# A change to a kernel

A Trainium2 kernel in raw Bass. Each change is traced through the code before it is run; then its result is given, and at the end why.

## The reference

~~~python
import numpy as np
import jax
import jax.numpy as jnp
def _softmax(x, axis=-1):
    return jax.nn.softmax(x, axis=axis)
def _gelu(x):
    return jax.nn.gelu(x, approximate=True)
def _silu(x):
    return jax.nn.silu(x)
def _sigmoid(x):
    return jax.nn.sigmoid(x)
def _layernorm(x, axis=-1, eps=1e-05):
    m = jnp.mean(x, axis=axis, keepdims=True)
    v = jnp.var(x, axis=axis, keepdims=True)
    return (x - m) / jnp.sqrt(v + eps)
def _scatter_add(tgt, idx, src, axis=0):
    return tgt.at[idx].add(src)
def _segment_sum(src, seg, n):
    return jax.ops.segment_sum(src, seg, n)
kernel_name = 'mk_gnn_resnorm_d2_gnn_r16_6e7d3a'
def setup_inputs(seed: int=0):
    np.random.seed(seed)
    _w = jnp.asarray
    def _rec_inputs():
        import jax
        import jax.numpy as jnp
        _gk = jax.random.key(seed)
        x = -0.0006008 + 1.001 * jax.random.normal(jax.random.fold_in(_gk, 1), (6250, 256), jnp.float32)
        src = jax.random.randint(jax.random.fold_in(_gk, 2), (100000,), 0, 6250, jnp.int32)
        dst = jnp.minimum((6250 * jax.random.uniform(jax.random.fold_in(_gk, 3), (100000,)) ** 2.0).astype(jnp.int32), 99999)
        _o = jnp.argsort(dst, stable=True)
        src = src[_o]
        dst = dst[_o]
        edge_attr_64 = -9.77346e-05 + 0.999888 * jax.random.normal(jax.random.fold_in(_gk, 12), (100000, 64), jnp.float32)
        return (x, src, dst, edge_attr_64)
    x, src, dst, edge_attr_64 = _rec_inputs()
    def _L0_gnn_setup():
        import jax, jax.numpy as jnp
        import numpy as np
        N_NODES = 625
        N_EDGES = 20000
        D = 256
        key = jax.random.key(seed)
        k1, k2, k3, k4, k5 = jax.random.split(key, 5)
        x = jax.random.normal(k1, (N_NODES, D), dtype=jnp.float32)
        src = jax.random.randint(k2, (N_EDGES,), 0, N_NODES, dtype=jnp.int32)
        dst = jax.random.randint(k3, (N_EDGES,), 0, N_NODES, dtype=jnp.int32)
        s = 1.0 / np.sqrt(D)
        theta_w = jax.random.uniform(k4, (D, D), jnp.float32, -s, s)
        theta_b = jnp.zeros((D,), jnp.float32)
        phi_w = jax.random.uniform(k5, (D, D), jnp.float32, -s, s)
        phi_b = jnp.zeros((D,), jnp.float32)
        return {'x': x, 'src': src, 'dst': dst, 'theta_w': theta_w, 'theta_b': theta_b, 'phi_w': phi_w, 'phi_b': phi_b}
    _L0_gnn_all = _L0_gnn_setup()
    _L0_gnn_in = {k: v for k, v in _L0_gnn_all.items() if k in ('theta_w', 'theta_b', 'phi_w', 'phi_b')}
    del _L0_gnn_all
    def _L1_gnn_setup():
        import jax, jax.numpy as jnp
        import numpy as np
        N_NODES = 3125
        N_EDGES = 50000
        FEAT = 256
        EDIM = 64
        OUT = 256
        key = jax.random.key(seed)
        ks = jax.random.split(key, 12)
        s_in = 1.0 / np.sqrt(FEAT)
        s_u = 1.0 / np.sqrt(OUT + EDIM)
        s_ro = 1.0 / np.sqrt(OUT)
        return {'x': jax.random.normal(ks[0], (N_NODES, FEAT), jnp.float32), 'he': jax.random.normal(ks[1], (N_EDGES, EDIM), jnp.float32), 'src': jax.random.randint(ks[2], (N_EDGES,), 0, N_NODES, jnp.int32), 'dst': jax.random.randint(ks[3], (N_EDGES,), 0, N_NODES, jnp.int32), 'W_in': jax.random.normal(ks[4], (FEAT, OUT), jnp.float32) * s_in, 'b_in': jnp.zeros((OUT,), jnp.float32), 'W_u0': jax.random.normal(ks[5], (OUT + EDIM, OUT), jnp.float32) * s_u, 'b_u0': jnp.zeros((OUT,), jnp.float32), 'W_u1': jax.random.normal(ks[6], (OUT + EDIM, OUT), jnp.float32) * s_u, 'b_u1': jnp.zeros((OUT,), jnp.float32), 'W_ro': jax.random.normal(ks[7], (OUT, OUT), jnp.float32) * s_ro, 'b_ro': jnp.zeros((OUT,), jnp.float32)}
    _L1_gnn_all = _L1_gnn_setup()
    _L1_gnn_in = {k: v for k, v in _L1_gnn_all.items() if k in ('W_in', 'b_in', 'W_u0', 'b_u0', 'W_u1', 'b_u1', 'W_ro', 'b_ro')}
    del _L1_gnn_all
    return {'x': x, 'src': src, 'dst': dst, 'edge_attr_64': edge_attr_64, 'L0_gnn_theta_w': _L0_gnn_in['theta_w'], 'L0_gnn_theta_b': _L0_gnn_in['theta_b'], 'L0_gnn_phi_w': _L0_gnn_in['phi_w'], 'L0_gnn_phi_b': _L0_gnn_in['phi_b'], 'L1_gnn_W_in': _L1_gnn_in['W_in'], 'L1_gnn_b_in': _L1_gnn_in['b_in'], 'L1_gnn_W_u0': _L1_gnn_in['W_u0'], 'L1_gnn_b_u0': _L1_gnn_in['b_u0'], 'L1_gnn_W_u1': _L1_gnn_in['W_u1'], 'L1_gnn_b_u1': _L1_gnn_in['b_u1'], 'L1_gnn_W_ro': _L1_gnn_in['W_ro'], 'L1_gnn_b_ro': _L1_gnn_in['b_ro']}
def reference(x, src, dst, edge_attr_64, L0_gnn_theta_w, L0_gnn_theta_b, L0_gnn_phi_w, L0_gnn_phi_b, L1_gnn_W_in, L1_gnn_b_in, L1_gnn_W_u0, L1_gnn_b_u0, L1_gnn_W_u1, L1_gnn_b_u1, L1_gnn_W_ro, L1_gnn_b_ro):
    import jax
    import jax.numpy as jnp
    def _L0_gnn_ref(x, src, dst, theta_w, theta_b, phi_w, phi_b):
        import jax, jax.numpy as jnp
        import numpy as np
        N_NODES = 625
        N_EDGES = 20000
        D = 256
        x_src = x[src]
        x_dst = x[dst]
        theta_x = (x_dst - x_src) @ theta_w.T + theta_b
        phi_x = x_src @ phi_w.T + phi_b
        e = jax.nn.relu(theta_x + phi_x)
        out = jax.ops.segment_max(e, dst, num_segments=x.shape[0])
        return jnp.where(jnp.isfinite(out), out, 0.0)
    def _L1_gnn_ref(x, he, src, dst, W_in, b_in, W_u0, b_u0, W_u1, b_u1, W_ro, b_ro):
        import jax, jax.numpy as jnp
        import numpy as np
        N_NODES = 3125
        N_EDGES = 50000
        FEAT = 256
        EDIM = 64
        OUT = 256
        n = x.shape[0]
        hv = x @ W_in + b_in
        deg = jax.ops.segment_sum(jnp.ones_like(dst, jnp.float32), dst, num_segments=n)
        has_in = (deg > 0)[:, None]
        for W, b in ((W_u0, b_u0), (W_u1, b_u1)):
            m = jnp.concatenate([hv[src], he], axis=-1)
            m = jax.nn.relu(m @ W + b)
            msg = jax.ops.segment_max(m, dst, num_segments=n)
            hv = jnp.where(has_in, msg + hv, hv)
        return jax.nn.relu(hv @ W_ro + b_ro)
    x = _layernorm(x + _L0_gnn_ref(x, src, dst, L0_gnn_theta_w, L0_gnn_theta_b, L0_gnn_phi_w, L0_gnn_phi_b), axis=-1)
    x = _layernorm(x + _L1_gnn_ref(x, edge_attr_64, src, dst, L1_gnn_W_in, L1_gnn_b_in, L1_gnn_W_u0, L1_gnn_b_u0, L1_gnn_W_u1, L1_gnn_b_u1, L1_gnn_W_ro, L1_gnn_b_ro), axis=-1)
    return x
_drawn_inputs = setup_inputs
def setup_inputs(seed=0):
    import zlib
    import numpy as np
    out = dict(_drawn_inputs(seed))
    spreads = {'L0_gnn_theta_b': (0.0, 0.1),
     'L0_gnn_phi_b': (0.0, 0.1),
     'L1_gnn_b_in': (0.0, 0.1),
     'L1_gnn_b_u0': (0.0, 0.1),
     'L1_gnn_b_u1': (0.0, 0.338),
     'L1_gnn_b_ro': (0.0, 0.315)}
    factors = {}
    for name, (base, spread) in spreads.items():
        noise = np.random.default_rng([zlib.crc32(name.encode()), seed]).standard_normal(out[name].shape)
        drawn = base * np.exp(spread * noise) if base else spread * noise
        out[name] = jnp.asarray(drawn.astype(out[name].dtype))
    for name, factor in factors.items():
        out[name] = (out[name] * factor).astype(out[name].dtype)
    return out
~~~

## The kernel

This version passes the check below. Parts that the changes do not touch are left out, as marked.

~~~python
import concourse.bass as bass
from concourse import mybir
from concourse.alu_op_type import AluOpType as ALU
from contextlib import ExitStack
P = 128
NODES, EDGES, D, ED = 6250, 100000, 256, 64
KH = D // P
BODY = 16
TURNS = -(-EDGES // (P * BODY))
STEPS = 2 * -(-EDGES // (2 * P))
STRIDE = TURNS * BODY
SLOTS = P * STEPS
GS = 2
GROUPS = STEPS // GS
G, H = 34, 24
SC = 8
SMALL_CHUNKS = 3
CHUNKS = -(-STEPS // SC)
NS = H // SC
HC = 8
HE_CHUNKS = -(-STEPS // HC)
NHE = 4
BANKS = 4
EDGE_BANKS = (3, 6, 6)
TILES = -(-NODES // P)
NPAD = TILES * P
NU = -(-TILES // 2)
ROUNDS = 3
EPS = 1e-5
LOWEST = -3.0e38
FAR = 1 << 20
NONE, SPARE = SLOTS, SLOTS + 1
ROW_BUFS, UNIT_BUFS = 8, 4
XT_FIRST, XT_UNITS = 4, 3
RAW = G
LATE_AT = (360, 720)
LATE = 4
LATE_ROWS = 16
CONV, NEXT0, NEXT1, OUT = range(4)
LATE_TURN = 3
WEIGHTS_AT = (LATE_TURN + 1) * BODY
FIRST_X_CHUNK = 20
assert TURNS == TILES and STRIDE % SC == 0 and H % SC == 0 and G % GS == 0 and STRIDE % HC == 0 and HC % GS == 0 and SC % GS == 0
assert STEPS % GS == 0 and BODY // 2 < STEPS - (TURNS - 1) * BODY <= BODY and GS == 2
def gnn_kernel(nc, a):
    f32, bf16, i32 = mybir.dt.float32, mybir.dt.bfloat16, mybir.dt.int32
    ACT = mybir.ActivationFunctionType
    tables = [nc.dram_tensor(f"table{r}", [NPAD, D], f32, kind="Internal").ap() for r in range(ROUNDS)]
    runs = nc.dram_tensor("runs", [SPARE + P, D], f32, kind="Internal").ap()
    runs_by_part = runs[0:SLOTS, :].rearrange("(p t) f -> p t f", p=P)
    x1T = nc.dram_tensor("x1T", [P, TILES * D], f32, kind="Internal").ap()
    msgT = nc.dram_tensor("msgT", [P, TILES * D], f32, kind="Internal").ap()
    late_src = nc.dram_tensor("late_src", [len(LATE_AT), P * LATE], i32, kind="Internal").ap()
    halves = lambda w: w.rearrange("(h k) o -> k h o", h=KH)
    flat = lambda t: t.rearrange("p k f -> p (k f)")
    ctx = ExitStack()
    with ctx:
        def sb(name, shape, dt=f32):
            return ctx.enter_context(nc.sbuf_tensor(name, shape, dt))
        def sem(name):
            return ctx.enter_context(nc.semaphore(name))
        x_sb = sb("x_sb", [P, TILES, D])
        hv_sb = sb("hv_sb", [P, TILES, D])
        gath = sb("gath", [P, G, D])
        hist = sb("hist", [P, H, D])
        he_sb = sb("he_sb", [P, NHE, HC // 2 * P])
        src_sb = sb("src_sb", [P, STEPS], i32)
        dst_f = sb("dst_f", [P, STEPS + 1])
        lift = sb("lift", [P, STEPS])
# ... lines 70 to 72 left out
        fix_rows = sb("fix_rows", [P, D])
        late_sb = sb("late_sb", [P, LATE, D])
        fix_T = sb("fix_T", [P, KH, P])
        joins_lift = sb("joins_lift", [P, P])
# ... lines 77 to 86 left out
        ones_bf = sb("ones_bf", [P, P], bf16)
        ident = sb("ident", [P, P])
        col_no = sb("col_no", [P, P])
        part_no = sb("part_no", [P, 1])
# ... lines 91 to 106 left out
        eps_col = sb("eps_col", [P, 1])
        scratch = lambda at, n: x_sb[:, at:at + n, :]
        w_phi, w_diff, w_inT, w_n0 = (scratch(2 * n, KH) for n in range(4))
        rest, b_full = scratch(8, 4), scratch(12, 4)
        part = [flat(scratch(16 + 2 * n, 2)).bitcast(bf16).rearrange("p (b f) -> p b f", f=D) for n in range(3)]
        b_add, none_row = x_sb[:, 22, :], x_sb[0:1, 23, :]
        b_in_cols = x_sb[:, 24, :].rearrange("p (h k) -> p h k", h=KH)
        lastrow, lastrow_i = x_sb[:, 25, 0:P], x_sb[:, 26, 0:P].bitcast(i32)
        dst_i = flat(scratch(27, 4))[:, 0:STEPS].bitcast(i32)
        def unit(u):
            return 2 * u, min(2 * u + 2, TILES)
        def slots(ring, first, bufs, u):
            at = first + 2 * (u % bufs)
            lo, hi = unit(u)
            return ring[:, at:at + hi - lo, :]
        xT_tiles = lambda u: hv_sb[:, unit(u)[0]:unit(u)[1], :]
        xT_parts = [(u, u + 1) for u in range(XT_FIRST)]
        xT_parts += [(u, min(u + XT_UNITS, NU)) for u in range(XT_FIRST, NU, XT_UNITS)]
        raw_T = lambda n: back_T[:, n % 2 * 2:n % 2 * 2 + 2, :]
        rows = lambda u: slots(gath, 0, ROW_BUFS, u)
        outs = lambda u: slots(gath, 2 * ROW_BUFS, UNIT_BUFS, u)
        turned = lambda u: slots(hist, 0, UNIT_BUFS, u)
        staged = lambda u: slots(hist, 2 * UNIT_BUFS, UNIT_BUFS, u)
        assert 2 * (ROW_BUFS + UNIT_BUFS) <= G and 4 * UNIT_BUFS <= H
        edge_ps = ctx.enter_context(nc.psum_tensor("edge_ps", [P, max(EDGE_BANKS), 2 * D], f32))
        side_ps = ctx.enter_context(nc.psum_tensor("side_ps", [P, 2, 2 * D], f32))
        wide = lambda u: (unit(u)[1] - unit(u)[0]) * D
        product_ps = lambda u: edge_ps[:, u % BANKS, 0:wide(u)]
        turned_ps = lambda u: edge_ps[:, BANKS + u % 4, 0:wide(u)] if u % 4 < 2 else side_ps[:, u % 4 - 2, 0:wide(u)]
        query_ps = edge_ps[:, BANKS:BANKS + 2, :].rearrange("p b f -> p (b f)")
        back_ps = side_ps[:, 0, 0:D]
        raw_ps = lambda n: side_ps[:, n % 2, :]
        weights_ps = [edge_ps[:, BANKS, :], edge_ps[:, BANKS + 1, :], side_ps[:, 0, :]]
        edge_bank = lambda r, t: edge_ps[:, t // 2 % EDGE_BANKS[r], :]
        join_ps = [edge_ps[:, BANKS + n, 0:D] for n in range(2)]
        cleared = sem("cleared")
        conv_loaded = sem("conv_loaded")
        edges_loaded = sem("edges_loaded")
        bits_loaded = sem("bits_loaded")
        w_loaded = sem("w_loaded")
        x_loaded = sem("x_loaded")
        none_written = sem("none_written")
        consts_made = sem("consts_made")
        setup_step = sem("setup_step")
        weights_mult = sem("weights_mult")
        xT_landed = [sem(f"xT_landed{b}") for b in range(len(xT_parts))]
        first_src = sem("first_src")
        raw_turned = sem("raw_turned")
        raw_out = sem("raw_out")
        staged_written = [sem(f"staged_written{b}") for b in range(UNIT_BUFS)]
        turned_written = [sem(f"turned_written{b}") for b in range(UNIT_BUFS)]
        out_written = [sem(f"out_written{b}") for b in range(UNIT_BUFS)]
        gathered = [sem(f"gathered{q}") for q in range(G // 2)]
        he_loaded = [sem(f"he_loaded{c}") for c in range(NHE)]
        group_summed = sem("group_summed")
        state_done = sem("state_done")
        stored = [sem(f"stored{c}") for c in range(NS)]
        query = sem("query")
        dst_rows = sem("dst_rows")
        back_loaded = [sem(f"back_loaded{b}") for b in range(4)]
        back_product = sem("back_product")
        back_kept = sem("back_kept")
        late_listed = sem("late_listed")
        late_landed = [sem(f"late_landed{n}") for n in range(ROUNDS * len(LATE_AT))]
        fix_turned = sem("fix_turned")
        fix_scanned = sem("fix_scanned")
        fix_back = sem("fix_back")
        fix_read = sem("fix_read")
# ... lines 175 to 183 left out
        turned_out = sem("turned_out")
        product = sem("product")
        product_out = sem("product_out")
        def landed(r, u):
            here = [16 * (hi - lo) for lo, hi in map(unit, range(u % ROW_BUFS, NU, ROW_BUFS))]
            return r * sum(here) + sum(here[:u // ROW_BUFS + 1])
        def pieces(c):
            lo, hi = c * SC, min((c + 1) * SC, STEPS)
            step = GS if c >= CHUNKS - SMALL_CHUNKS else SC
            return [(t, min(t + step, hi)) for t in range(lo, hi, step)]
        def stores(n):
            return sum(len(pieces(m % CHUNKS)) for m in range(n % NS, n + 1, NS))
        def groups_to(s):
            return s // STRIDE * GROUPS + min(s % STRIDE // GS + 1, GROUPS)
        def late_group(t):
            return next((n for n, first in enumerate(LATE_AT) if first <= t < first + LATE), None)
        def by_pool(t):
            return t < STEPS and late_group(t) is None
        def pairs_in_slot(s):
            return sum(by_pool(2 * q % STRIDE) for q in range(s // 2 % (G // 2), s // 2 + 1, G // 2))
        def edge_rows(s):
            n = late_group(s % STRIDE)
            if n is not None:
                return late_sb[:, s % STRIDE - LATE_AT[n]:s % STRIDE - LATE_AT[n] + 2, :]
            return gath[:, s % G:s % G + 2, :]
        def uses(n, u):
            return n * len(range(u % UNIT_BUFS, NU, UNIT_BUFS)) + u // UNIT_BUFS
        def all_written(sems, n):
            return [(sems[b], 16 * uses(n, b)) for b in range(UNIT_BUFS)]
        conv_loads = [(w_theta[:, :, :], halves(a["theta_wT"])), (w_phi, halves(a["phi_wT"]))]
        edge_loads = [
            (src_sb[:, RAW:], a["src"][:, RAW:]), (dst_i, a["dst"]),
        ]
        edge_bits = [
            (next_i[0:P - 1, 0:1], a["dst"][1:P, 0:1]), (next_i[0:P - 1, 1:2], a["dst"][1:P, STEPS - 1:STEPS]),
            (lastrow_i, a["dst_last"].partition_broadcast(P)),
        ]
        weight_loads = [
            (w_inT, halves(a["W_inT"])), (w_n0, halves(a["W_u0"][0:D, :])),
            (w_n1[:, :, :], halves(a["W_u1"][0:D, :])), (w_ro[:, :, :], halves(a["W_ro"])),
            (b_in_col[:, :], a["b_in"].rearrange("(h k) -> k h", h=KH)),
            (rest[:, CONV, :], a["theta_b"].partition_broadcast(P)), (b_add, a["phi_b"].partition_broadcast(P)),
            (rest[:, NEXT0, :], a["b_u0"].partition_broadcast(P)), (rest[:, NEXT1, :], a["b_u1"].partition_broadcast(P)),
# ... lines 227 to 229 left out
        CLEARS = 3
        setup_at = {}
        BACKS = ROUNDS * TILES
        def first_feed(n):
            return max(0, n - TILES) if n <= 2 * TILES else 2 * n - 3 * TILES
        def feeds(n):
            return range(first_feed(n), first_feed(n + 1))
        def fed_tile(f):
            return TILES + f if f < TILES else (3 * TILES + f) // 2
        def back_tiles(r, i):
            if r == 0 and i < 2 * (LATE_TURN + 2):
                return range(max(0, 2 * (i - LATE_TURN - 2)), max(0, 2 * (i - LATE_TURN - 1)))
            return range(i, i + 1)
        block = ctx.enter_context(nc.Block())
        @block.vector
        def _(dve):
            V = nc.vector
            after = V.drain
            def reached(name, ins):
                ins.then_inc(setup_step, 1)
                setup_at[name] = len(setup_at) + 1
            V.memset(next_i[:, :], FAR).then_inc(cleared, 1)
            V.memset(w_e[0][:, :], 0.0).then_inc(cleared, 1)
            V.memset(w_e[1][:, :], 0.0).then_inc(cleared, 1)
            reached("none row", V.memset(none_row, LOWEST))
            dve.wait_ge(conv_loaded, 16 * len(conv_loads))
            reached("conv weights", V.tensor_tensor(w_diff, w_phi, w_theta[:, :, :], ALU.subtract))
# ... lines 257 to 282 left out
            def pick_rows(along):
                V.drain()
                V.tensor_scalar(above, along, bounds[:, 0:1], None, ALU.is_ge)
                V.drain()
                V.scalar_tensor_tensor(onehot[:, :], along, bounds[:, 1:2], above, ALU.is_lt,
                                       ALU.mult).then_inc(query, 1)
            def find_ends(q, nodes, at, by):
                dve.wait_ge(dst_rows, q + 1)
                V.tensor_scalar(junk[:, :], query_ps[:, 0:STEPS], nodes, 0.0, ALU.is_le, ALU.add,
# ... lines 292 to 301 left out
                V.tensor_scalar(bounds[:, :], bounds[:, :], by, None, ALU.subtract)
                V.tensor_scalar(node_no[:, :], node_no[:, :], by, None, ALU.add).then_inc(query, 1)
            pick_rows(lastrow)
            find_ends(0, dst_f[:, STEPS - 1:STEPS], at_end[:, 0:1], 0.0)
# ... lines 306 to 314 left out
            def bias_columns():
                dve.wait_ge(w_loaded, 16 * len(weight_loads))
                for h in range(KH):
                    last = V.tensor_copy(b_in_cols[:, h, :], b_in_col[:, h:h + 1].to_broadcast([P, P]))
                reached("b_in columns", last)
# ... lines 320 to 342 left out
            def edge_maxima(r):
                for t in range(STEPS):
# ... lines 345 to 354 left out
                    if s % GS == 0:
                        dve.wait_ge(group_summed, groups_to(s))
                    V.drain()
                    edges = edge_bank(r, t)[:, t % 2 * D:(t % 2 + 1) * D]
# ... lines 359 to 367 left out
            def join_runs(r):
                dve.wait_ge(fix_turned, r + 1)
                for h in range(KH):
                    V.tensor_tensor_scan(fix_T[:, h, :], joins_lift[:, :], join_ps[0][:, h * P:(h + 1) * P], 0.0,
                                         ALU.add, ALU.max).then_inc(fix_scanned, 1)
                dve.wait_ge(fix_back, r + 1)
                dve.wait_ge(fix_read, 16 * (r + 1))
                V.tensor_tensor(fix_rows[:, :], join_ps[1], fix_rows[:, :], ALU.max).then_inc(fix_joined, 1)
# ... lines 376 to 402 left out
            def add_product(u, y):
                lo, hi = unit(u)
                dve.wait_ge(row_landed[u % ROW_BUFS], landed(0, u))
                return V.tensor_tensor(y, y, flat(hv_sb[:, lo:hi, :]), ALU.add)
            def stage_with_base(u):
                lo, hi = unit(u)
                dve.wait_ge(product, 2 * NU + u + 1)
                if uses(2, u):
                    dve.wait_ge(staged_written[u % UNIT_BUFS], 16 * uses(2, u))
                V.tensor_tensor(flat(staged(u)), product_ps(u), flat(hv_sb[:, lo:hi, :]), ALU.add).then_inc(product_out, 1)
            def add_base(u, y):
                lo, hi = unit(u)
                dve.wait_ge(product, 3 * NU + u + 1)
                if u >= UNIT_BUFS:
                    dve.wait_ge(normed, NU + u - UNIT_BUFS + 1)
                return V.tensor_tensor(y, product_ps(u), flat(hv_sb[:, lo:hi, :]), ALU.add)
            edge_maxima(0)
            join_runs(0)
# ... lines 421 to 431 left out
            norm_units(1, staged, add_base)
        @block.sync
        def _(sp):
            sp.dma_start(src_sb[:, 0:RAW], a["src"][:, 0:RAW]).then_inc(first_src, 16)
            for to, of in conv_loads:
                sp.dma_start(to, of).then_inc(conv_loaded, 16)
            for to, of in edge_loads:
                sp.dma_start(to, of).then_inc(edges_loaded, 16)
            def write_table(r, u):
                lo, hi = unit(u)
                sp.wait_ge(product_out, r * NU + u + 1)
                sp.dma_start(tables[r][lo * P:hi * P, :].rearrange("(k p) f -> p k f", p=P),
                             staged(u)).then_inc(staged_written[u % UNIT_BUFS], 16)
            def write_turned(r, u):
                lo, hi = unit(u)
                sp.wait_ge(turned_out, r * NU + u + 1)
                sp.dma_start((x1T, msgT)[r][:, lo * D:hi * D], flat(turned(u))).then_inc(turned_written[u % UNIT_BUFS], 16)
            late_regs = [nc.sync.alloc_register(f"late_reg{k}") for k in range(LATE_ROWS)]
            def late_rows(r, c):
                for n, first in enumerate(LATE_AT):
                    batches = P * LATE // LATE_ROWS
                    i = c - (first // SC - 2 - batches)
                    if not 0 <= i < batches:
                        continue
                    if i == 0 and n == 0:
                        sp.wait_ge(late_listed, 16 * len(LATE_AT))
                        for written, m in all_written(staged_written, r + 1):
                            sp.wait_ge(written, m)
                    if i == 0 and r + n > 0:
                        before = (r, n - 1) if n > 0 else (r - 1, len(LATE_AT) - 1)
                        sp.wait_ge(group_summed, groups_to(before[0] * STRIDE + LATE_AT[before[1]] + LATE - 1))
                    nc.sync.load(late_regs, late_src[n:n + 1, i * LATE_ROWS:(i + 1) * LATE_ROWS])
                    for k, reg in enumerate(late_regs):
                        p, t = divmod(i * LATE_ROWS + k, LATE)
                        row = nc.sync.snap(reg, min_val=0, max_val=NPAD - 1)
                        sp.dma_start(late_sb[p:p + 1, t, :], tables[r][bass.DynSlice(row, 1), :]
                                     ).then_inc(late_landed[r * len(LATE_AT) + n], 16)
            def store_runs(r):
                for c in range(CHUNKS):
                    late_rows(r, c)
                    if r == 0 and 0 <= c - FIRST_X_CHUNK < TILES:
                        i = c - FIRST_X_CHUNK
                        if i == 0:
                            sp.wait_ge(setup_step, setup_at["all"])
                            sp.wait_ge(none_written, 16)
                        sp.dma_start(x_sb[:, i, :], a["x"][i * P:(i + 1) * P, :]).then_inc(x_loaded, 16)
                    n = r * CHUNKS + c
                    for t, end in pieces(c):
                        s = r * STRIDE + t
                        sp.wait_ge(state_done, groups_to(r * STRIDE + end - 1))
                        sp.dma_start(runs_by_part[:, t:end, :], hist[:, s % H:s % H + end - t, :]
                                     ).then_inc(stored[n % NS], 16)
            def write_out(u):
                lo, hi = unit(u)
                sp.wait_ge(normed, NU + u + 1)
                if hi < TILES:
                    sp.dma_start(a["out"][lo * P:hi * P, :].rearrange("(k p) f -> p k f", p=P),
                                 outs(u)).then_inc(out_written[u % UNIT_BUFS], 16)
                else:
                    left = NODES - lo * P
                    sp.dma_start(a["out"][lo * P:NODES, :], outs(u)[0:left, 0, :]).then_inc(out_written[u % UNIT_BUFS], 16)
            for n, first in enumerate(LATE_AT):
                with nc.allow_non_contiguous_dma("small layouts"):
                    sp.dma_start(late_src[n:n + 1, :].rearrange("o (p k) -> (o p) k", k=LATE), a["src"][:, first:first + LATE]
                                 ).then_inc(late_listed, 16)
            for u in range(NU):
                write_table(0, u)
            sp.wait_ge(setup_step, setup_at["none row"])
            sp.dma_start(runs[NONE:NONE + 1, :], none_row).then_inc(none_written, 16)
            store_runs(0)
            for u in range(NU + 1):
# ... lines 503 to 512 left out
            store_runs(2)
            for u in range(NU):
                write_out(u)
            for written, n in all_written(out_written, 1):
                sp.wait_ge(written, n)
        @block.gpsimd
        def _(pool):
            nc.gpsimd.iota(col_no[:, :], [[1, P]], base=0, channel_multiplier=0,
                           allow_small_or_imprecise_dtypes=True).then_inc(consts_made, 1)
            nc.gpsimd.iota(part_no[:, :], [[0, 1]], base=0, channel_multiplier=1,
                           allow_small_or_imprecise_dtypes=True).then_inc(consts_made, 1)
            pool.wait_ge(cleared, 1)
            for to, of in edge_bits:
                with nc.allow_non_contiguous_dma("small layouts"):
                    pool.dma_start(to, of).then_inc(bits_loaded, 16)
            def gather_edges(r):
                for t in filter(by_pool, range(STEPS)):
                    s = r * STRIDE + t
                    if s % GS == 0 and s >= G:
                        pool.wait_ge(group_summed, groups_to(s - G))
                    if s == RAW:
                        pool.wait_ge(edges_loaded, 16 * len(edge_loads))
                        for written, n in all_written(staged_written, 1):
                            pool.wait_ge(written, n)
                    pool.indirect_dma_start(gath[:, s % G, :], None, a["x"] if s < RAW else tables[r],
                                            bass.IndirectOffsetOnAxis(src_sb[:, t:t + 1], 0)
                                            ).then_inc(gathered[s % G // 2], 16)
            def join_partitions(r):
                for n in range((r + 1) * CHUNKS - NS, (r + 1) * CHUNKS):
                    pool.wait_ge(stored[n % NS], 16 * stores(n))
                if r == 0:
                    pool.wait_ge(setup_step, setup_at["rows to fix"])
                pool.indirect_dma_start(fix_rows[:, :], None, runs[0:SLOTS, :],
                                        bass.IndirectOffsetOnAxis(fix_from[:, 0:1], 0)).then_inc(fix_read, 16)
                pool.wait_ge(fix_joined, r + 1)
                pool.indirect_dma_start(runs, bass.IndirectOffsetOnAxis(fix_to[:, 0:1], 0), fix_rows[:, :],
                                        None).then_inc(fix_written, 16)
            def gather_maxima(r):
                pool.wait_ge(fix_written, 16 * (r + 1))
                if r == 0:
                    pool.wait_ge(none_written, 16)
                    pool.wait_ge(query, 2 * (TILES + 1))
                for u in range(NU):
                    lo, hi = unit(u)
                    if u >= ROW_BUFS and r == 0:
                        pool.wait_ge(normed, u - ROW_BUFS + 1)
                    elif u >= ROW_BUFS:
                        pool.wait_ge(tile_turned, r * NU + u - ROW_BUFS + 1)
                    for k in range(hi - lo):
                        pool.indirect_dma_start(rows(u)[:, k, :], None, runs[0:SPARE, :],
                                                bass.IndirectOffsetOnAxis(end_row[:, lo + k:lo + k + 1], 0)
                                                ).then_inc(row_landed[u % ROW_BUFS], 16)
            for r in range(ROUNDS):
                if r == 0:
                    pool.wait_ge(first_src, 16)
                else:
                    for written, n in all_written(staged_written, r + 1):
                        pool.wait_ge(written, n)
                    for written, n in all_written(turned_written, r):
                        pool.wait_ge(written, n)
                gather_edges(r)
                join_partitions(r)
                gather_maxima(r)
        @block.scalar
        def _(act):
            A = nc.scalar
            def stage(r, u):
                act.wait_ge(product, r * NU + u + 1)
                if uses(r, u):
                    act.wait_ge(staged_written[u % UNIT_BUFS], 16 * uses(r, u))
                A.copy(flat(staged(u)), product_ps(u)).then_inc(product_out, 1)
            def load_he(r, c):
                n = (r - 1) * HE_CHUNKS + c
                if n >= NHE:
                    act.wait_ge(group_summed, groups_to(STRIDE + (n - NHE + 1) * HC - 1))
                lo, hi = c * HC // 2 * P, min((c + 1) * HC, STEPS) // 2 * P
                act.dma_start(he_sb[:, n % NHE, 0:hi - lo], a["he"][:, lo:hi]).then_inc(he_loaded[n % NHE], 16)
            def load_back(n):
                r, i = n // TILES, n % TILES
                for s, f in enumerate(feeds(n)):
                    if f >= 4:
                        act.wait_ge(back_product, fed_tile(f - 4) + 1)
                    of = (x1T, msgT)[s]
                    act.dma_start(back_T[:, f % 4, :], of[:, i * D:(i + 1) * D]).then_inc(back_loaded[f % 4], 16)
            def keep_back(n):
                act.wait_ge(back_product, n + 1)
                A.copy(hv_sb[:, n % TILES, :], back_ps).then_inc(back_kept, 1)
# ... lines 600 to 612 left out
            def first_he(r):
                for c in range(NHE):
                    load_he(r, c)
            def turn_out(r, u):
                act.wait_ge(tile_turned, r * NU + u + 1)
                if r * NU + u >= UNIT_BUFS:
                    act.wait_ge(product, (r + 1) * NU + u - UNIT_BUFS + 1)
                if r < 2 and uses(r, u):
                    act.wait_ge(turned_written[u % UNIT_BUFS], 16 * uses(r, u))
                if r == 0:
                    A.copy(flat(turned(u)), turned_ps(u)).then_inc(turned_out, 1)
                else:
                    A.activation(flat(turned(u)), turned_ps(u), ACT.Relu).then_inc(turned_out, 1)
            def deviations(n, u):
                lo, hi = unit(u)
                at = u % UNIT_BUFS
                act.wait_ge(aggregated, n * NU + u + 1)
                A.activation(std[:, at, :], mv[:, at, :, 1], ACT.Sqrt, bias=eps_col[:, 0:1]).then_inc(std_ready, 1)
            def normalise(n, u, to, of):
                lo, hi = unit(u)
                at = u % UNIT_BUFS
                act.wait_ge(shift_ready, n * NU + u + 1)
                for k in range(hi - lo):
                    last = A.activation(to[:, k, :], of[:, k, :], ACT.Identity, bias=shift[:, at, k:k + 1],
                                        scale=rstd[:, at, k:k + 1])
                last.then_inc(normed, 1)
# ... lines 639 to 643 left out
            for n in range(RAW // 2):
                act.wait_ge(raw_turned, n + 1)
                if n >= 2:
                    act.wait_ge(group_summed, n - 1)
                A.copy(flat(raw_T(n)), raw_ps(n)).then_inc(raw_out, 1)
            act.wait_ge(cleared, CLEARS)
# ... lines 650 to 687 left out
        def _(pe):
            T = nc.tensor
            def linear(to, lefts, rights, bias=None):
                terms = [(left[:, h * P:(h + 1) * P], right[:, h, :]) for left, right in zip(lefts, rights) for h in range(KH)]
                for m, (left, right) in enumerate(terms):
                    last = T.matmul(to, left, right, start=(m == 0), stop=(bias is None and m == len(terms) - 1))
                if bias is not None:
                    last = T.matmul(to, ones_bf[:, :], b_parts[:, bias, :], start=False, stop=True)
                return last
            def pick(q):
                pe.wait_ge(query, 2 * q + 1)
                for lo, hi in ((0, 2 * D), (2 * D, STEPS + 1)):
                    last = T.matmul(query_ps[:, lo:hi], onehot[:, :], dst_f[:, lo:hi], start=True, stop=True)
                last.then_inc(dst_rows, 1)
            def multiply(r, u, left, right, bias=None):
                if r == ROUNDS and u >= BANKS:
                    pe.wait_ge(summed, u - BANKS + 1)
                elif r * NU + u >= BANKS:
                    pe.wait_ge(product_out, r * NU + u - BANKS + 1)
                lo, hi = unit(u)
                for k in range(hi - lo):
                    last = linear(product_ps(u)[:, k * D:(k + 1) * D], [left[:, k, :]], [right], bias)
                last.then_inc(product, 1)
            def back(n):
                r = n // TILES
                if n == 0:
                    pe.wait_ge(setup_step, setup_at["all"])
                for f in feeds(n):
                    pe.wait_ge(back_loaded[f % 4], 16 * (f // 4 + 1))
                if n > 0:
                    pe.wait_ge(back_kept, n)
                lefts = [back_T[:, f % 4, :] for f in feeds(n)] if r > 0 else [hv_sb[:, n, :]]
                linear(back_ps, lefts, ((w_theta,), (w_in_n1,), (w_in_ro, w_ro))[r],
                       (CONV, NEXT1, OUT)[r]).then_inc(back_product, 1)
            def multiply_weights():
                pe.wait_ge(setup_step, setup_at["b_in columns"])
                rights = (w_n0, w_n1, w_ro)
                for n, w in enumerate(rights):
                    for m in range(KH):
                        for h in range(KH):
                            T.matmul(weights_ps[n][:, m * D:(m + 1) * D], w_inT[:, h, m * P:(m + 1) * P], w[:, h, :],
                                     start=(h == 0), stop=(h == KH - 1))
                for w, to in zip(rights, (edge_ps[:, 3, 0:D], edge_ps[:, 3, D:], side_ps[:, 1, 0:D])):
                    for h in range(KH):
                        last = T.matmul(to, b_in_cols[:, h, :], w[:, h, :], start=(h == 0), stop=(h == KH - 1))
                last.then_inc(weights_mult, 1)
            def turn_raw(n):
                pe.wait_ge(gathered[n], 2 * 16)
                if n >= 2:
                    pe.wait_ge(raw_out, n - 1)
                for k in range(2):
                    for h in range(KH):
                        last = T.transpose(raw_ps(n)[:, k * D + h * P:k * D + (h + 1) * P],
                                           gath[:, 2 * n + k, h * P:(h + 1) * P], ident[:, :])
                last.then_inc(raw_turned, 1)
            def multiply_raw(n):
                if n + 1 < RAW // 2:
                    turn_raw(n + 1)
                pe.wait_ge(raw_out, n + 1)
                for k in range(2):
                    last = linear(edge_bank(0, 2 * n)[:, k * D:(k + 1) * D], [raw_T(n)[:, k, :]], [w_diff])
                return last
            def wait_rows(s):
                r, t = divmod(s, STRIDE)
                n = late_group(t)
                if n is None:
                    pe.wait_ge(gathered[s % G // 2], 2 * 16 * pairs_in_slot(s))
                elif t == LATE_AT[n]:
                    pe.wait_ge(late_landed[r * len(LATE_AT) + n], 16 * P * LATE)
            def first_rows():
                turn_raw(0)
                for g in range(GROUPS):
                    turn_no, at = g // (BODY // GS), g % (BODY // GS) * GS
                    if g == 0:
                        pe.wait_ge(product_out, NU)
                    if g * GS >= 2 * EDGE_BANKS[0]:
                        pe.wait_ge(state_done, g - 2 * EDGE_BANKS[0] // GS + 1)
                    for t in range(g * GS, (g + 1) * GS, 2):
                        if t < RAW:
                            last = multiply_raw(t // 2)
                        else:
                            wait_rows(t)
                            last = T.matmul(edge_bank(0, t), ident[:, :], flat(edge_rows(t)), start=True, stop=True)
                    last.then_inc(group_summed, 1)
                    if at == GS:
                        pick(turn_no + 1)
                    if at == BODY // 4:
                        for t in back_tiles(0, turn_no):
                            back(t)
                    if turn_no == LATE_TURN and at == BODY // 2 + GS:
                        multiply_weights()
            def messages(r):
                for g in range(GROUPS):
                    c = (r - 1) * HE_CHUNKS + g * GS // HC
                    if g * GS % HC == 0:
                        pe.wait_ge(he_loaded[c % NHE], 16 * (c // NHE + 1))
                    if g * GS >= 2 * EDGE_BANKS[r]:
                        pe.wait_ge(state_done, r * GROUPS + g - 2 * EDGE_BANKS[r] // GS + 1)
                    for t in range(g * GS, (g + 1) * GS, 2):
                        s = r * STRIDE + t
                        bank = edge_bank(r, t)
                        at = s % HC // 2 * P
                        T.matmul(bank, he_sb[:, c % NHE, at:at + P], w_e[r - 1][:, :], start=True, stop=False)
                        wait_rows(s)
                        last = T.matmul(bank, ident[:, :], flat(edge_rows(s)), start=False, stop=True)
                    last.then_inc(group_summed, 1)
                    if g % (BODY // GS) == BODY // GS // 4:
                        back(r * TILES + g // (BODY // GS))
            def turn(r, u, of):
                if r * NU + u >= 4:
                    pe.wait_ge(turned_out, r * NU + u - 3)
                lo, hi = unit(u)
                for k in range(hi - lo):
                    for h in range(KH):
                        last = T.transpose(turned_ps(u)[:, k * D + h * P:k * D + (h + 1) * P],
                                           of[:, k, h * P:(h + 1) * P], ident[:, :])
                last.then_inc(tile_turned, 1)
            pe.wait_ge(setup_step, setup_at["conv weights"])
            for u in range(NU):
                for n, (first, end) in enumerate(xT_parts):
                    if u == first:
                        pe.wait_ge(xT_landed[n], 16)
                multiply(0, u, xT_tiles(u), w_diff)
            pick(0)
            for r in range(ROUNDS):
                if r == 0:
                    first_rows()
                else:
                    pe.wait_ge(product_out, (r + 1) * NU)
                    messages(r)
                pe.wait_ge(state_done, (r + 1) * GROUPS)
                if r == 0:
                    pe.wait_ge(query, 2 * (TILES + 1))
                at = (r * STRIDE + STEPS - 1) % H
                for h in range(KH):
                    last = T.transpose(join_ps[0][:, h * P:(h + 1) * P], hist[:, at, h * P:(h + 1) * P], ident[:, :])
                last.then_inc(fix_turned, 1)
                pe.wait_ge(fix_scanned, KH * (r + 1))
                for h in range(KH):
                    last = T.transpose(join_ps[1][:, h * P:(h + 1) * P], fix_T[:, h, :], ident[:, :])
                last.then_inc(fix_back, 1)
                pe.wait_ge(fix_joined, r + 1)
                pe.wait_ge(back_kept, (r + 1) * TILES)
                for u in range(NU + 1):
                    if u < NU and r == 0:
                        lo, hi = unit(u)
                        pe.wait_ge(normed, u + 1)
                        turn(0, u, x_sb[:, lo:hi, :])
                    elif u < NU:
                        pe.wait_ge(row_landed[u % ROW_BUFS], landed(r, u))
                        turn(r, u, rows(u))
                    if u > 0:
                        pe.wait_ge(turned_out, r * NU + u)
                        multiply(r + 1, u - 1, turned(u - 1), (w_in_n0, w_n1, w_ro)[r], NEXT0 if r == 0 else None)
def kernel(x, src, dst, edge_attr_64, L0_gnn_theta_w, L0_gnn_theta_b, L0_gnn_phi_w, L0_gnn_phi_b, L1_gnn_W_in,
# ... lines 843 to 846 left out
    def pad(v, n, fill=0):
        v = np.asarray(v)
        return np.concatenate([v, np.full((n - v.shape[0],) + v.shape[1:], fill, v.dtype)])
# ... lines 850 to 867 left out
    for name, v in arrays.items():
        v = np.ascontiguousarray(v)
        given[f"in_{name}"] = v
        aps[name] = nc.dram_tensor(f"in_{name}", v.shape, mybir.dt.from_np(v.dtype), kind="ExternalInput").ap()
    aps["out"] = nc.dram_tensor("out_nodes", [NODES, D], mybir.dt.float32, kind="ExternalOutput").ap()
# ... lines 873 to 875 left out
~~~

## The check

Each version is built for the chip and then run in the instruction-level simulator with its race detector on. The run must end, and the outputs must be finite and agree with the reference within bounds. A version can fail by a data race, a semaphore race, a deadlock, NaN or inf, wrong values, a read of memory that it has not written, or a refusal by the build. The simulator fills memory that was never written with NaN and refuses most reads of bytes that still belong to an earlier tile.

## Change 1, to the kernel above

~~~diff
--- before.py
+++ after.py
@@ -463,8 +463,9 @@
                     nc.sync.load(late_regs, late_src[n:n + 1, i * LATE_ROWS:(i + 1) * LATE_ROWS])
                     for k, reg in enumerate(late_regs):
                         p, t = divmod(i * LATE_ROWS + k, LATE)
-                        row = nc.sync.snap(reg, min_val=0, max_val=NPAD - 1)
-                        sp.dma_start(late_sb[p:p + 1, t, :], tables[r][bass.DynSlice(row, 1), :]
+                        row = nc.sync.snap(reg, min_val=0, max_val=(NPAD - 1)*1024)
+                        flatb = tables[r].rearrange("n f -> (n f)").bitcast(mybir.dt.uint8)
+                        sp.dma_start(late_sb[p:p + 1, t, :].bitcast(mybir.dt.uint8), flatb[bass.DynSlice(row, 1024)].rearrange("(o f) -> o f", o=1)
                                      ).then_inc(late_landed[r * len(LATE_AT) + n], 16)
             def store_runs(r):
                 for c in range(CHUNKS):
~~~

### Trace

1. The single hunk, in `late_rows`:
   - `max_val` of the `snap` goes from `NPAD - 1` to `(NPAD - 1)*1024`.
   - A new name `flatb` views `tables[r]` as a flat uint8 array.
   - The DMA destination becomes `late_sb[p:p+1, t, :]` bitcast to uint8.
   - The source becomes `flatb[bass.DynSlice(row, 1024)]` with a leading dim of 1.
   - The semaphore `late_landed[...]`, the increment 16, the loops and every wait stay.

2. Sizes. STEPS = 2 * 391 = 782, TILES = 49, NPAD = 6272. A table row is 256 fp32 = 1024 bytes, so `flatb` has 6272 * 1024 = 6,422,528 elements. The destination is 256 * 4 = 1024 bytes in one partition. Source and destination shapes are both [1, 1024] uint8, so the shapes agree. Both sides are uint8, so no cast is asked of the SP queue.

3. Does the declared range go out of bounds? The largest start is 6271 * 1024 = 6,421,504, and adding 1024 gives 6,422,528, exactly the end. The bound fits the byte view, so no complaint arises there.

4. Is the uint8 operand legal at any start? The Trainium skill's SBUF page says a 1-byte dtype may start anywhere, so neither an odd DRAM start nor the bitcast destination meets the element-alignment rule. Nothing printed makes the build refuse it.

5. Counts and order. `batches` = 128 * 4 / 16 = 32. For n = 0, i = c - 11, so c runs 11..42; for n = 1, i = c - 56, so c runs 56..87. Each batch issues 16 DMAs, giving 512 DMAs per group and 8192 on `late_landed`. The tensor engine waits on `16 * P * LATE` = 8192. The counts match as before.

6. Can the reads meet unwritten or racing table bytes? Before the first batch of a round SP waits on `all_written(staged_written, r + 1)`, which covers all NU units of table r. Reuse of `late_sb` is still held by `group_summed`. Any byte of the table has landed by then, so no race and no unwritten read comes from the change.

7. What does `row` hold? `nc.sync.load(late_regs, late_src[...])` loads int32 values. `late_src` is filled from `a["src"][:, first:first + LATE]`, the same array whose columns feed `src_sb` for `IndirectOffsetOnAxis(src_sb[:, t:t + 1], 0)`, a row index. The earlier line also used it as `tables[r][bass.DynSlice(row, 1), :]` with a maximum of NPAD - 1. So it holds a node number, 0..6249. Parts of `kernel` are left out, but the diff alters nothing there.

8. Does anything multiply it by 1024? The register goes from `load` to `snap` to `DynSlice(row, 1024)`. `DynSlice` takes a start in elements of the indexed axis; in the old form the axis stepped one row, in the new one it steps one byte. Only the declared maximum was scaled. `bass.ts` is the form that multiplies, and it is not used.

9. By hand: node 0 reads bytes 0..1023, row 0, correct. Node 3000 should start at 3,072,000 but starts at byte 3000, which is row 2, byte 952. Node 6249 starts at byte 6249, in row 6, one byte past a float boundary. All late reads fall in rows 0..7.

10. What bits result? A node number not divisible by 4, about three of four, gives floats assembled across two neighbours. For remainder 1 the new top byte is the low mantissa byte of the next float, practically random for fp32 matmul results. The exponent is all ones in about 1 of 256 elements. A group has 512 rows of 256 elements, about 98,000 misaligned ones, so hundreds of NaN patterns and many values near 1e38.

11. Do they spread? `T.matmul(edge_bank(0, t), ident[:, :], flat(edge_rows(t)), ...)` multiplies each by 0 or 1 and sums over the partitions. NaN times 0 is NaN, so one bad partition spoils that column on all 128 output partitions. This first occurs in round 0 at t = 360. `edge_maxima` is partly left out, so whether its max keeps a NaN is not shown; the PSUM contents already hold it. If it were dropped, values near 1e38 would still reach the layer norm, where squares overflow.

12. Weighing. Ordering, counts, bounds and shapes close. The unscaled byte offset is certain on every schedule. It is met as NaN in round 0's edge bank; finite wrong values are the lesser alternative if NaN were swallowed. The forecast is NaN or inf.

Verdict before the run: it produces NaN or inf (chance of passing: 3 in 100).

### Result

The version produced NaN or inf.

~~~text
NonfiniteError: late_sb has 140 nan elements, 0.213623046875%
~~~

## Trying a fix

Step 8 found this fault: an unscaled node number used as a byte start. The 140 nan elements in `late_sb` are 0.2136% of 65,536, which is `P` by 2 by `D`, one pair from `edge_rows`. The start needs a factor of 1024, and `snap` the bound `NPAD - 1`.

~~~diff
--- before.py
+++ after.py
@@ -464,7 +464,7 @@
                     for k, reg in enumerate(late_regs):
                         p, t = divmod(i * LATE_ROWS + k, LATE)
-                        row = nc.sync.snap(reg, min_val=0, max_val=(NPAD - 1)*1024)
+                        row = nc.sync.snap(reg, min_val=0, max_val=NPAD - 1)
                         flatb = tables[r].rearrange("n f -> (n f)").bitcast(mybir.dt.uint8)
-                        sp.dma_start(late_sb[p:p + 1, t, :].bitcast(mybir.dt.uint8), flatb[bass.DynSlice(row, 1024)].rearrange("(o f) -> o f", o=1)
+                        sp.dma_start(late_sb[p:p + 1, t, :].bitcast(mybir.dt.uint8), flatb[bass.DynSlice(row * 1024, 1024)].rearrange("(o f) -> o f", o=1)
                                      ).then_inc(late_landed[r * len(LATE_AT) + n], 16)
             def store_runs(r):
~~~

Node number times 1024 is the first byte of its row, and the bound 6271 gives a last start of 6,421,504, which ends exactly at 6,422,528. The flat byte copy, the counts and the waits stay. The new risk is the product: the build has to accept arithmetic on the snapped value, carry its range and find registers for it. Expressions are lowered to register operations, so a pass is likely. Chance of passing: 85 in 100.

The patched version passed the check.

The run confirms the cause and shows that the build accepts `row * 1024`; the patched version was not run on a chip. The patch cures the fault: the flat byte view, the waits and the counts of the change stay, and only the start and the declared bound differ. Another place to mend is the view, since slicing the row axis of `tables[r]` needs no product. The two changed lines were not tested apart.

## Why change 1 failed

A dynamic start counts elements of the sliced axis, as the code shows: in `tables[r][bass.DynSlice(row, 1), :]` one element of that axis is a whole row, and on the flat uint8 view it is one byte. Before the change the row axis itself supplied the factor, so a plain node number from `late_src` was the right start. A chip would read the same wrong bytes (not run).

The trace in hindsight. Steps 8 and 9 decided it, and both hold: no line scaled the register. Step 10's estimate also holds: 98,304 misaligned elements per group at 1 in 256 is about 384, or about 192 in a two-step operand, against 140 reported. Step 12 is false in "It is met as NaN in round 0's edge bank": the message names `late_sb`, the matmul's operand. Step 11's round 0 and t = 360 is likely but not in the message, and its fallback through the layer norm rested on the partly left-out `edge_maxima`; the fallback was not needed. The passing run, with the product as the only change to the start, settles that the slice does not scale it. No second fault showed.

To carry over. When a dynamic slice is moved from a row axis to a flattened axis, check that the start it is given is the row number times the row's elements on that axis (its bytes on a uint8 view), and that not merely the declared `max_val` was scaled; a bound that fits the view says nothing about the value.
